# A change to a kernel

A Trainium2 kernel in raw Bass. Each change is traced through the code before it is run; then its result is given, and at the end why.

## The inputs

The reference program's inputs, by name, type and shape:

~~~text
L0_attn_x: float32 [8, 256, 128]
L0_attn_in_w: float32 [256, 128]
L0_attn_in_b: float32 [256]
L0_attn_conv_w: float32 [256, 1, 4]
L0_attn_conv_b: float32 [256]
L0_attn_xp_w: float32 [32, 256]
L0_attn_xp_b: float32 [32]
L0_attn_out_w: float32 [128, 16]
L0_attn_out_b: float32 [128]
L0_ffn_w1_w: float32 [512, 128]
L0_ffn_w1_s: float32 [512]
L0_ffn_w2_w: float32 [512, 128]
L0_ffn_w2_s: float32 [512]
L0_ffn_h1_w: float32 [512, 512]
L0_ffn_h1_s: float32 [512]
L0_ffn_h2_w: float32 [512, 512]
L0_ffn_h2_s: float32 [512]
L0_ffn_w3_w: float32 [128, 512]
L0_ffn_w3_s: float32 [128]
L1_attn_wq: float32 [128, 1024]
L1_attn_wk: float32 [128, 1024]
L1_attn_wv: float32 [128, 1024]
L1_attn_wo: float32 [1024, 128]
L1_attn_W1: float32 [16, 64, 64]
L1_attn_b1: float32 [16, 1, 64]
L1_attn_theta: float32 [16, 64, 1]
L1_attn_theta_bias: float32 [16, 1, 1]
L1_attn_alpha: float32 [64]
L1_attn_gamma: float32 [16, 1, 64]
L1_attn_beta: float32 [16, 1, 64]
L1_ffn_gate_w: float32 [8, 128]
L1_ffn_gate_b: float32 [8]
L1_ffn_w1: float32 [8, 128, 512]
L1_ffn_b1: float32 [8, 512]
L1_ffn_w2: float32 [8, 512, 128]
L1_ffn_b2: float32 [8, 128]
L1_ffn_sw1: float32 [128, 512]
L1_ffn_sb1: float32 [512]
L1_ffn_sw2: float32 [512, 128]
L1_ffn_sb2: float32 [128]
~~~

## The kernel

This version passes the check below. Parts that the changes do not touch are left out, as marked.

~~~python
from contextlib import ExitStack
import concourse.bass as bass
from concourse import mybir
F32 = mybir.dt.float32
F32R = mybir.dt.float32r
U32 = mybir.dt.uint32
ALU = mybir.AluOpType
ACT = mybir.ActivationFunctionType
AX_X = mybir.AxisListType.X
P = 128
BATCH, SEQ, D = 8, 256, 128
TOK = BATCH * SEQ
NB = 512
NBLK = TOK // NB
BPB = NB // SEQ
HID = 512
KC = HID // P
DI, NST, TAPS = 256, 16, 4
DC = DI // P
PAD = TAPS - 1
NH, HD, CH = 16, 64, 64
NCH = SEQ // CH
NQ = NH // 2
QD = NQ * HD
EXP = 8
NE = EXP + 1
NT = TOK // P
QUADS = 10
HALF = 32
SLOTS = QUADS * 4 * P
# ... lines 31 to 40 left out
M_CENTER, M_MEAN, M_NEG, M_IDENT = range(4)
class Signal:
    def __init__(self, sem, per):
        self.sem, self.per = sem, per
    def at(self, i, k):
        return i * self.per + (k + self.per)
    def before(self, i, k):
        return i * self.per + k
def build(nc, a, out):
    with ExitStack() as ctx:
        def sb(name, shape, dt=F32):
            return ctx.enter_context(nc.sbuf_tensor(name, shape, dt))
        def sem(name):
            return ctx.enter_context(nc.semaphore(name))
# ... lines 55 to 60 left out
        xn = sb("xn", [P, TOK])
        mats = sb("mats", [P, 4 * P])
        cols = sb("cols", [P, NCOLS])
        def mat(n):
            return mats[:, n * P:(n + 1) * P]
# ... lines 66 to 72 left out
        wq = sb("wq", [P, 2, NH * HD], F32R)
        wk = sb("wk", [P, 2, NH * HD], F32R)
        wt = sb("wt", [P, 2, NH * HD], F32R)
        sw1 = sb("sw1", [P, 2, HID], F32R)
        xb_s = sb("xb_s", [P, 2, NB], F32R)
        shift = sb("shift", [HALF + 1, NH * HD], F32R)
        both = sb("both", [HALF + 1, P], F32R)
        wo = sb("wo", [P, NQ, D])
        sw2 = sb("sw2", [P, KC, D])
        wtile = sb("wtile", [P, 3, 2, HID])
# ... lines 83 to 89 stand in the diff
        tile_e = sb("tile_e", [P, QUADS * 4], U32)
        mb2 = sb("mb2", [EXP, D])
        gw = sb("gw", [P, NH + EXP])
        w_th, gate_w = gw[:, 0:NH], gw[:, NH:NH + EXP]
        wqo = sb("wqo", [P, D])
# ... lines 95 to 101 stand in the diff
            used[0] += n
            assert used[0] <= 12288
            return work[:, used[0] - n:used[0]]
        hpad = cut(DC * BPB * (PAD + SEQ)).rearrange("p (c b s) -> p c b s", c=DC, b=BPB)
        conv = cut(DC * NB).rearrange("p (c n) -> p c n", c=DC)
        hs = cut(DC * NB).rearrange("p (c n) -> p c n", c=DC)
        u0 = cut(KC * NB).rearrange("p (c n) -> p c n", c=KC)
        g1 = cut(KC * NB).rearrange("p (c n) -> p c n", c=KC)
        g2 = u0
        ssm = cut(5 * NB).rearrange("p (c n) -> p c n", c=5)
        res = cut(NB)
# ... lines 113 to 116 left out
        xqT = cut(NQ * NB).rearrange("p (q n) -> p q n", q=NQ)
        hid = cut(KC * NB).rearrange("p (f n) -> p f n", f=KC)
        hidt = cut(2 * KC * P).rearrange("p (b f t) -> p b f t", b=2, f=KC)
        combT = l0[0:EXP, 5 * NH * HD:5 * NH * HD + NB]
        xh, gx, eg, esum, ktok = (l0[:, n * NH * HD:(n + 1) * NH * HD] for n in range(5))
# ... lines 122 to 150 left out
        rows, steps, ends, tiles, bases = (acc[:, 1536 + n:1536 + n + w] for n, w in (
# ... lines 152 to 154 left out
        share = small[:, 256:256 + 2 * NT]
        zeros = ybuf[:, 1, 0]
        ps = ctx.enter_context(nc.psum_tensor("ps", [P, 8 * NB], F32))
        def bank(n, rows=P, a0=0):
            return ps[a0:a0 + rows, n * NB:(n + 1) * NB]
# ... lines 160 to 163 left out
        ys_dram = nc.dram_tensor("ys_dram", (SLOTS, D), F32, kind="Internal").ap()
# ... lines 165 to 194 left out
            sem(n) for n in ("b_gate", "b_gz", "b_th", "b_idx", "b_comb", "b_ct", "b_ctc"))
        b_eta, c_st = sem("b_eta"), sem("c_st")
        b_xs = signal("b_xs", 2)
        x_st = sem("x_st")
        x_ld = sem("x_ld")
# ... lines 200 to 208 stand in the diff
        z_ve = signal("z_ve", 2 * NCH)
        z_r = signal("z_r", 2 * NCH)
        z_xh = signal("z_xh", 2 * NCH)
        z_eg = signal("z_eg", 2 * NCH)
        z_es = signal("z_es", 2 * NCH)
        q_pe = signal("q_pe", 2 * NCH)
        q_sq = signal("q_sq", 2 * NCH)
        q_ve = signal("q_ve", 2 * NCH)
        q_r = signal("q_r", 2 * NCH)
        q_n = signal("q_n", 2 * NCH)
        t_out = signal("t_out", 1)
        t_res = signal("t_res", 1)
        t_dma = sem("t_dma")
        b_step = sem("b_step")
        RING0 = 4
        ring = []
        def ring_pair(kind, i, c, who):
            ring.extend(((kind, i, (c, p)), who) for p in range(2))
        def ring_each(kind, i, who):
# ... lines 228 to 277 stand in the diff
        ring_no = {k: n for n, (k, _) in enumerate(ring)}
# ... lines 279 to 287 stand in the diff
            return t[:, :].rearrange("p (q h d) -> p h q d", h=2, d=HD)[:, p]
        def by_batch(t):
            return t.rearrange("p (b c k) -> p b c k", b=BPB, c=NCH)
        def by_chunk(t):
            return t.rearrange("p (c b k) -> p b c k", b=BPB, c=NCH)
        def over_d(t):
            return t.unsqueeze(2).to_broadcast([P, NQ, HD])
        def qd(t):
            return t.rearrange("p (q d) -> p q d", q=NQ)
        def blk(i):
            return bass.ds(i * NB, NB)
        block = ctx.enter_context(nc.Block())
        @block.sync
        def _(sp):
# ... lines 302 to 319 left out
            sp.dma_start(e_init[:, :], a["e_init"]).then_inc(ld_c, 16)
            sp.dma_start(wo[:, :, :], a["wo"]).then_inc(ld_c, 16)
            sp.dma_start(gg[:, :], a["gamma_row"].partition_broadcast(P)).then_inc(ld_c, 16)
            sp.dma_start(gb[:, :], a["beta_row"].partition_broadcast(P)).then_inc(ld_c, 16)
            sp.dma_start(wqT, a["wqT"]).then_inc(ld_c, 16)
            sp.dma_start(wkT, a["wkT"]).then_inc(ld_c, 16)
            sp.dma_start(sw2[:, :, :], a["mw2"][:, EXP * KC:, :]).then_inc(ld_m, 16)
            sp.dma_start(sw1_f, a["mw1"][:, EXP, :]).then_inc(ld_s, 16)
            sp.wait_ge(zeroed, 1)
            sp.dma_start(xs_dram.rearrange("(t p) d -> p t d", p=P),
                         zeros.unsqueeze(1).to_broadcast([P, SLOTS // P, D])).then_inc(z_st, 16)
# ... lines 331 to 336 left out
            def comb_of(i):
                if i:
                    sp.wait_ge(t_out.sem, t_out.at(i - 1, 1))
                sp.dma_start(combT[:, :].rearrange("e (j t) -> e j t", t=P),
                             comb_by_e[:, i * NCH:(i + 1) * NCH, :]).then_inc(b_cld.sem, 16)
            def slots_in(n):
                if n >= 2:
                    sp.wait_ge(r_act, taken_no["qt", n - 2, 0])
                sp.dma_start(xg[:, n % 2], xs_dram[n * 4 * P:(n + 1) * 4 * P].rearrange("(t p) d -> p t d", p=P))\
# ... lines 346 to 352 stand in the diff
                             a["mw2"].rearrange("p (e k) d -> p e k d", k=KC)[:, bass.ds(e, 1)]).then_inc(w_ld[k % 3], 16)
            comb_of(0)
            sp.wait_ge(b_bias, 1)
            sp.wait_ge(x_st, NBLK * 16)
            sp.dma_start(acc[:, :], x_dram).then_inc(x_ld, 16)
            sp.wait_ge(b_tile, 1)
            sp.wait_ge(x_sc, 2 * NT * 16)
# ... lines 360 to 362 left out
            slots_in(1)
            for k in range(4 * QUADS):
                n = k // 4
                if k + 3 < 4 * QUADS:
                    weights_in(k + 3)
# ... lines 368 to 381 stand in the diff
        def _(pool):
            pool.memset(eps_ln[:, 0:1], LN_EPS).then_inc(eps_set, 1)
            pool.memset(eps_ln[:, 1:2], TTT_EPS).then_inc(eps_set, 1)
            pool.memset(hpad[:, :, :, 0:PAD], 0.0).then_inc(pads_set, 1)
            pool.memset(small[:, 384:400], -0.5).then_inc(eps_set, 1)
# ... lines 387 to 394 left out
            done = [0]
            def step(ins):
                done[0] += 1
                ins.then_inc(p_pool, 1)
                pool.wait_ge(p_pool, done[0])
# ... lines 400 to 419 left out
            def split_tokens(i):
                pool.tensor_copy(xb_s[:, 0], xn[:, i * NB:(i + 1) * NB]).then_inc(b_xs.sem, 1)
# ... lines 422 to 424 left out
            def query_deviations(i, c):
                for p in range(2):
                    pool.wait_ge(q_ve.sem, q_ve.at(i, 2 * c + p + 1))
                    pool.tensor_tensor(small[:, 240 + 8 * p:248 + 8 * p], small[:, 224 + 8 * p:232 + 8 * p],
                                       small[:, 384:392], ALU.pow).then_inc(q_r.sem, 1)
            moved = {"out": 0, "in": 0}
            def scatter_rows(count):
                for _ in range(count):
                    s, j = divmod(moved["out"], NT)
                    moved["out"] += 1
                    if s == 0 and j == 0:
                        pool.wait_ge(z_st, 16)
                        pool.wait_ge(b_pos, 1)
                        pool.wait_ge(r_act, taken_no["x", 0, 3])
                    pool.indirect_dma_start(xs_dram, bass.IndirectOffsetOnAxis(
                        ap=pos[:, s * NT + j:s * NT + j + 1], axis=0), xtok[:, j, :], None).then_inc(x_sc, 16)
            def gather_rows(count):
                for _ in range(count):
                    b, k = divmod(moved["in"], 8)
                    moved["in"] += 1
                    at = (k % 2) * NT + b * 4 + k // 2
# ... lines 446 to 460 stand in the diff
                for c in range(NCH):
                    for p in range(2):
# ... lines 463 to 473 stand in the diff
        def _(pe):
            def layernorm(turn):
                base = turn * NBLK
                with pe.Fori(0, NBLK) as i:
                    pe.matmul(ps[:, bass.ds(i * 2 * NB, NB)], mat(M_CENTER), x_sb[:, blk(i)],
                              start=True, stop=True).then_inc(ln_centred, 1)
                for i in range(NBLK):
                    pe.wait_ge(ln_sq, i + base + 1)
                    for j in range(NB // P):
                        mm = pe.matmul(ps[:, bass.ds(i * 2 * NB + (NB + j), 1)],
                                       lsq[:, bass.ds(i * NB + j * P, P)], mats[:, M_MEAN * P:M_MEAN * P + 1],
                                       start=True, stop=True)
                    mm.then_inc(ln_var, 1)
# ... lines 487 to 494 left out
            with pe.Fori(0, NBLK) as i:
                for m in range(DC):
                    pe.wait_ge(a_g2.sem, a_g2.before(i, 2 + m + 1))
# ... lines 498 to 512 left out
                for k in range(KC):
                    pe.wait_ge(a_u.sem, a_u.at(i, k + 1))
                    for m in range(KC):
                        mm = pe.matmul(bank(2 + m), h1[:, k, m * P:(m + 1) * P], u0[:, k],
# ... lines 517 to 519 left out
                for k in range(KC):
                    pe.wait_ge(a_g1.sem, a_g1.at(i, k + 1))
                    for m in range(KC):
                        mm = pe.matmul(bank((6 + m) % 8), h2[:, k, m * P:(m + 1) * P], g1[:, k],
# ... lines 524 to 543 left out
            for q in range(NQ):
                mm = pe.matmul(bank(7)[:, NH:2 * NH].rearrange("p (h q) -> p q h", h=2)[:, q],
# ... lines 546 to 554 left out
            def free(kind, i, which):
                n = ring_no[kind, i, which]
                if n >= 3:
                    k, who = ring[n - 3]
                    pe.wait_ge(who, taken_no[k])
                return bank(ring_bank((kind, i, which)))
            def product(to, left, right, closed=True):
                for n, (l, r) in enumerate(((0, 0), (1, 0), (0, 1))):
                    mm = pe.matmul(to, left(l), right(r), start=(n == 0), stop=(closed and n == 2))
                return mm
            def project_keys(i):
                pe.wait_ge(b_xs.sem, b_xs.at(i, 2))
                for q in range(NQ):
                    product(free("k", i, q), lambda s: wk[:, s, q * P:(q + 1) * P],
                            lambda s: xb_s[:, s]).then_inc(r_pe, 1)
            def project_queries(i):
                for q in range(NQ):
                    product(free("q", i, q), lambda s: wq[:, s, q * P:(q + 1) * P],
                            lambda s: xb_s[:, s]).then_inc(r_pe, 1)
            def project_targets(i, c):
                for p in range(2):
                    to = free("t", i, (c, p))
                    product(to, lambda s: xb_s[:, s, c * P:(c + 1) * P], lambda s: by_parity(wt[:, s], p), False)
                    pe.matmul(to, both[:, :], by_parity(shift, p), start=False, stop=True).then_inc(r_pe, 1)
            def turn(kind, i, c, pair):
                for s in range(2):
                    to = free(kind, i, (c, s))
                    for n in range(4):
                        mm = pe.transpose(to[:, n * P:(n + 1) * P], pair(4 * s + n), mat(M_IDENT))
                    mm.then_inc(r_pe, 1)
# ... lines 585 to 589 left out
            def shared_up(i):
                for f in range(KC):
                    product(free("su", i, f), lambda s: sw1[:, s, f * P:(f + 1) * P],
                            lambda s: xb_s[:, s]).then_inc(r_pe, 1)
            def slots_turned(n):
                pe.wait_ge(xg_ld[n % 2], 16 * (n // 2 + 1))
                to = free("qt", n, 0)
# ... lines 597 to 638 stand in the diff
                    for q in range(NQ):
                        for b in range(BPB):
                            r = slice(64 * p, 64 * p + 64)
                            at = (to + p) * NB + q * HD
                            fr = c * P + b * CH
# ... lines 644 to 675 stand in the diff
                pe.wait_ge(r_act, taken_no["su", i, KC - 1])
                pe.wait_ge(ld_m, 16)
                pe.matmul(bank(7), wqo[:, :], xn[:, i * NB:(i + 1) * NB], start=True, stop=False)
# ... lines 679 to 696 stand in the diff
            mm.then_inc(b_gate, 1)
            for g in range(4):
                to = free("x", 0, g)
                for n in range(4):
                    mm = pe.transpose(to[:, n * P:(n + 1) * P], xn[:, (4 * g + n) * P:(4 * g + n + 1) * P],
                                      mat(M_IDENT))
                mm.then_inc(r_pe, 1)
# ... lines 704 to 706 left out
            pe.transpose(ps[:, NB:NB + P], comb_all, mat(M_IDENT)).then_inc(b_ct, 1)
            pe.wait_ge(b_mask, 1)
            pe.matmul(bank(2)[:, 0:P], lower, mask, start=True, stop=False)
            pe.matmul(bank(2)[:, 0:P], all_ones, ahead, start=False, stop=True)
            pe.matmul(bank(2)[:, P:P + EXP], all_ones, within.rearrange("p (e j) -> p e j", e=EXP)[:, :, NT - 1],
# ... lines 712 to 781 stand in the diff
                base = turn * NBLK
                with act.Fori(0, NBLK) as i:
                    act.wait_ge(ln_centred, i + base + 1)
                    act.activation(lsq[:, blk(i)], ps[:, bass.ds(i * 2 * NB, NB)],
                                   ACT.Square).then_inc(ln_sq, 1)
                with act.Fori(0, NBLK) as i:
                    act.wait_ge(ln_var, i + base + 1)
                    act.activation(dev[:, bass.ds(i * 4, 4)], ps[:, bass.ds(i * 2 * NB + NB, 4)],
                                   ACT.Sqrt, bias=eps_ln[:, 0:1]).then_inc(ln_sd, 1)
                with act.Fori(0, NBLK) as i:
                    act.wait_ge(ln_bc, i + base + 1)
                    act.activation(lsq[:, blk(i)], ps[:, bass.ds(i * 2 * NB + NB, NB)],
                                   ACT.Copy).then_inc(ln_rb, 1)
# ... lines 795 to 798 left out
            with act.Fori(0, NBLK) as i:
                for m in range(DC):
                    act.wait_ge(a_in.sem, a_in.at(i, m + 1))
                    act.wait_ge(a_conv.sem, a_conv.before(i, m + 1))
                    act.activation(hpad[:, m, :, PAD:PAD + SEQ], bank(m).rearrange("p (b s) -> p b s", b=BPB),
                                   ACT.Identity, bias=col("in_b", m)).then_inc(a_pad.sem, 1)
                for m in range(KC):
                    act.wait_ge(a_w12.sem, a_w12.at(i, m + 1))
                    if m == 0:
                        act.wait_ge(a_w3.sem, a_w3.before(i, 1))
                    act.activation(u0[:, m], bank((2 + 2 * m) % 8), ACT.Silu,
                                   scale=col("w1_s", m)).then_inc(a_silu.sem, 1)
# ... lines 811 to 829 left out
            def take(kind, i, which):
                act.wait_ge(r_pe, ring_no[kind, i, which] + 1)
                return bank(ring_bank((kind, i, which)))
            def keys_in(i):
                for q in range(NQ):
                    src = take("k", i, q)
# ... lines 836 to 838 left out
            def queries_in(i):
                for q in range(NQ):
                    src = take("q", i, q)
                    act.wait_ge(t_out.sem, t_out.before(i, 1))
                    act.activation(xqT[:, q], src, ACT.Copy).then_inc(r_act, 1)
            def keys_by_token(i, c):
                for p in range(2):
                    src = take("kt", i, (c, p))
                    if c or i:
                        act.wait_ge(r_pe, ring_no["w", i if c else i - 1, ((c or NCH) - 1, 1)] + 1)
                    act.activation(ktok[:, p * QD:(p + 1) * QD], src, ACT.Copy).then_inc(r_act, 1)
            def queries_turned(i, c):
                for s in range(2):
                    act.activation(xqT[:, 4 * s:4 * s + 4, c * P:(c + 1) * P],
                                   take("v", i, (c, s)).rearrange("p (q t) -> p q t", q=4),
                                   ACT.Copy).then_inc(r_act, 1)
            def key_squares(i, c):
                for p in range(2):
                    act.wait_ge(z_pe.sem, z_pe.at(i, 2 * c + p + 1))
                    act.wait_ge(z_eg.sem, z_eg.at(i, 2 * c) if c else z_eg.before(i, 2 * NCH))
                    act.activation(sq[:, p * QD:(p + 1) * QD], bank(p), ACT.Square).then_inc(z_sq.sem, 1)
            def query_squares(i, c):
                for p in range(2):
                    act.wait_ge(q_pe.sem, q_pe.at(i, 2 * c + p + 1))
                    act.activation(sq2[:, p * QD:(p + 1) * QD], bank(2 + p), ACT.Square)\
                        .then_inc(q_sq.sem, 1)
            def shared_gelus(i):
                act.wait_ge(t_out.sem, t_out.before(i, 1))
                for f in range(KC):
                    act.activation(hid[:, f], take("su", i, f), ACT.Gelu,
                                   bias=col("b1", EXP * KC + f)).then_inc(r_act, 1)
# ... lines 870 to 899 stand in the diff
                    src = take("t", i, (c, p))
                    if c >= 2:
                        act.wait_ge(z_eg.sem, z_eg.at(i, 2 * c - 2))
                    else:
                        act.wait_ge(z_eg.sem, z_eg.before(i, 2 * NCH - 2 + 2 * c))
                    act.activation(ttok[:, c % 2, p * QD:(p + 1) * QD], src, ACT.Copy).then_inc(r_act, 1)
            act.wait_ge(b_gz, 1)
            act.activation(route, route, ACT.Tanh, scale=0.5).then_inc(b_th, 1)
# ... lines 908 to 937 stand in the diff
                targets_in(i, 2)
                key_squares(i, 2)
# ... lines 940 to 969 stand in the diff
            def layernorm(turn):
                base = turn * NBLK
                with dve.Fori(0, NBLK) as i:
                    dve.wait_ge(ln_sd, i + base + 1)
                    d = dev[:, bass.ds(i * 4, 4)]
                    dve.reciprocal(d, d).then_inc(ln_rs, 1)
                    dve.wait_ge(ln_rs, i + base + 1)
                    for j in range(NB // P):
                        ins = ts(lsq[:, bass.ds(i * NB + j * P, P)], mat(M_IDENT), dev[:, bass.ds(i * 4 + j, 1)],
                                 float(P), ALU.mult, ALU.mult)
                    ins.then_inc(ln_dg, 1)
# ... lines 981 to 991 left out
            with dve.Fori(0, NBLK) as i:
# ... lines 993 to 996 left out
                for m in range(DC):
# ... lines 998 to 1001 left out
                    for t in range(1, TAPS):
                        dve.wait_ge(a_step, i * (DC * (TAPS - 1)) + (m * (TAPS - 1) + t))
                        ins = stt(o, hpad[:, m, :, t:t + SEQ], col("conv_w", m * TAPS + t), o, ALU.mult, ALU.add)
# ... lines 1005 to 1069 left out
            def take(kind, i, which):
                dve.wait_ge(r_pe, ring_no[kind, i, which] + 1)
                return bank(ring_bank((kind, i, which)))
# ... lines 1073 to 1098 left out
            def add_routed(i):
                dve.wait_ge(f_pe, i + 1)
                dve.wait_ge(t_res.sem, t_res.at(i, 1))
                o = by_batch(acc[:, i * NB:(i + 1) * NB])
                tt(o, by_chunk(bank(7)), o, ALU.add).then_inc(f_res, 1)
# ... lines 1104 to 1240 left out
            def tile_tables():
# ... lines 1242 to 1253 left out
                for f in range(KC):
                    ins = tt(t4[:, :, f], by_tile(matched),
                             col("b1", 0, EXP * KC).rearrange("p (e f) -> p f e", f=KC)[:, f].unsqueeze(1)
                             .to_broadcast([P, 4 * QUADS, EXP]), ALU.mult)
                link(ins)
                dve.tensor_reduce(b1t[:, :], table.rearrange("p (t e) -> p t e", e=EXP), AX_X, ALU.add)\
                    .then_inc(b_bias, 1)
            key_variances(0, 0)
            for i in range(NBLK):
                for c in range(NCH):
                    past = (i, c - 1) if c else (i - 1, NCH - 1)
                    older = (i, c - 2) if c >= 2 else (i - 1, NCH - 2 + c)
                    if older[0] >= 0:
                        normalise_queries(*older)
# ... lines 1268 to 1273 stand in the diff
                    if past[0] >= 0 and c < NCH - 1:
# ... lines 1275 to 1282 stand in the diff
            query_variances(NBLK - 1, 3)
# ... lines 1284 to 1290 stand in the diff
    from concourse.bass_utils import run_bass_kernel_spmd as run
    v = {k: np.ascontiguousarray(x) for k, x in v.items()}
    def A(n):
        return v["L0_attn_" + n]
    def M(n):
# ... lines 1296 to 1325 left out
        at, n = COLS[name]
# ... lines 1327 to 1336 left out
    e_init = np.zeros((P, NH * HD), f)
    e_init[0] = e_init[64] = T("b1").reshape(NH * HD)
# ... lines 1339 to 1362 left out
~~~

## The check

Each version is built for the chip and then run in the instruction-level simulator with its race detector on. The run must end, and the outputs must be finite and agree with the reference within bounds. A version can fail by a data race, a semaphore race, a deadlock, NaN or inf, wrong values, a read of memory that it has not written, or a refusal by the build. The simulator fills memory that was never written with NaN and refuses most reads of bytes that still belong to an earlier tile.

## Change 1, to the kernel above

~~~diff
--- before.py
+++ after.py
@@ -83,7 +83,7 @@
         xg = sb("xg", [P, 2, 4, D])
         xgT = sb("xgT", [P, 2, NB])
         ybuf = sb("ybuf", [P, 2, 4, D])
-        got = sb("got", [P, 2, 8, D])
+        got = sb("got", [P, NBLK, 8, D])
         acc = sb("acc", [P, TOK])
         b1t = sb("b1t", [P, QUADS * 4 * KC])
         pos = sb("pos", [P, 2 * NT], U32)
@@ -95,7 +95,7 @@
         w_init = sb("w_init", [P, QD])
         e_init = sb("e_init", [P, NH * HD])
         gg = sb("gg", [P, NH * HD])
-        gb = sb("gb", [P, NH * HD])
+        gb = got[:, 0].rearrange("p k d -> p (k d)")
         work = sb("work", [P, 12288])
         used = [0]
         def cut(n):
@@ -200,9 +200,9 @@
         b_cld = signal("b_cld", 16)
         b_mask, b_rank, b_pos, b_tile, b_bias = (sem(n) for n in ("b_mask", "b_rank", "b_pos", "b_tile", "b_bias"))
         zeroed, z_st = sem("zeroed"), sem("z_st")
-        x_sc, g_ld = sem("x_sc"), [sem("g_ld0"), sem("g_ld1")]
+        x_sc, g_ld = sem("x_sc"), [sem("g_ld" + str(b)) for b in range(NBLK)]
         xg_ld, w_ld, y_st = ([sem(n + str(m)) for m in range(k)] for n, k in (("xg_ld", 2), ("w_ld", 3), ("y_st", 2)))
-        d_pe, y_ev, g_sc, f_pe, f_res = (sem(n) for n in ("d_pe", "y_ev", "g_sc", "f_pe", "f_res"))
+        g_sc, f_pe, f_res = (sem(n) for n in ("g_sc", "f_pe", "f_res"))
         r_pe, r_act, r_dve = sem("r_pe"), sem("r_act"), sem("r_dve")
         z_pe = signal("z_pe", 2 * NCH)
         z_sq = signal("z_sq", 2 * NCH)
@@ -228,50 +228,63 @@
             ring.extend(((kind, i, q), who) for q in range(NQ))
         def ring_shared(i):
             ring.extend((("su", i, f), r_act) for f in range(KC))
-        def ring_quad(n):
-            ring.append((("qt", n, 0), r_act))
-        def ring_tiles(n, *which):
-            ring.extend((("mu", n, t), r_act) for t in which)
-        def quads(i):
-            return range(5 * i - 5, 5 * i) if 0 < i < NBLK - 1 else ()
+        TILES = 4 * QUADS
+        STEPS = {(0, 3): 5, (1, 0): 5, (1, 1): 2, (1, 2): 6, (1, 3): 5,
+                 (2, 0): 5, (2, 1): 2, (2, 2): 6, (2, 3): 5, (3, 0): 1}
+        assert sum(STEPS.values()) == TILES + 2
+        def steps_before(i, c):
+            return sum(n for at, n in STEPS.items() if at < (i, c))
+        def steps_of(i, c, a, z):
+            n, at = STEPS.get((i, c), 0), steps_before(i, c)
+            return range(at + min(a, n), at + min(z, n))
+        def ring_tiles(steps):
+            for k in steps:
+                if k == 0:
+                    ring.append((("qt", 0, 0), r_act))
+                if k >= 2:
+                    ring.append((("y", k - 2, 0), r_act))
+                if (k + 1) % 4 == 0 and k + 1 < TILES:
+                    ring.append((("qt", (k + 1) // 4, 0), r_act))
+                if k < TILES:
+                    ring.append((("mu", k, 0), r_act))
         ring.extend((("x", 0, g), r_act) for g in range(4))
         ring_each("k", 0, r_act)
         ring_pair("t", 0, 0, r_act)
         for i in range(NBLK):
-            qs = quads(i)
             ring_pair("kt", i, 0, r_act)
             if i:
                 ring_pair("v", i - 1, 2, r_act)
+            ring_tiles(steps_of(i, 0, 0, 3))
             ring_pair("t", i, 1, r_act)
             if i == 0:
                 ring_shared(0)
-            if qs:
-                ring_quad(qs[0])
-                ring_tiles(qs[0], 0, 1, 2, 3)
+            ring_tiles(steps_of(i, 0, 3, 9))
             ring_pair("w", i, 0, r_dve)
             ring_pair("kt", i, 1, r_act)
             if i:
                 ring_pair("v", i - 1, 3, r_act)
+            ring_tiles(steps_of(i, 1, 0, 1))
             ring_each("q", i, r_act)
+            ring_tiles(steps_of(i, 1, 1, 9))
             ring_pair("t", i, 2, r_act)
             ring_pair("w", i, 1, r_dve)
             ring_pair("kt", i, 2, r_act)
             if i:
                 ring_shared(i)
+            ring_tiles(steps_of(i, 2, 0, 1))
             ring_pair("v", i, 0, r_act)
-            for n in qs[1:3]:
-                ring_quad(n)
-                ring_tiles(n, 0, 1, 2, 3)
+            ring_tiles(steps_of(i, 2, 1, 4))
             ring_pair("t", i, 3, r_act)
+            ring_tiles(steps_of(i, 2, 4, 9))
             ring_pair("w", i, 2, r_dve)
             ring_pair("kt", i, 3, r_act)
             ring_pair("v", i, 1, r_act)
-            for n in qs[3:5]:
-                ring_quad(n)
-                ring_tiles(n, 0, 1, 2, 3)
+            ring_tiles(steps_of(i, 3, 0, 3))
             if i + 1 < NBLK:
                 ring_each("k", i + 1, r_act)
+                ring_tiles(steps_of(i, 3, 3, 4))
                 ring_pair("t", i + 1, 0, r_act)
+            ring_tiles(steps_of(i, 3, 4, 9))
             ring_pair("w", i, 3, r_dve)
         ring_pair("v", NBLK - 1, 2, r_act)
         ring_pair("v", NBLK - 1, 3, r_act)
@@ -279,9 +292,7 @@
         taken_no = {}
         for s in (r_act, r_dve):
             taken_no.update({k: n + 1 for n, k in enumerate(k for k, who in ring if who is s)})
-        bank7 = [("y", 0), ("out", 0), *(("y", n) for n in range(1, 6)), ("out", 1),
-                 *(("y", n) for n in range(6, QUADS)), ("out", 2), ("fin", 0), ("fin", 1), ("fin", 2),
-                 ("out", 3), ("fin", 3)]
+        bank7 = [("out", 0), ("out", 1), ("out", 2), ("fin", 0), ("fin", 1), ("fin", 2), ("out", 3)]
         def ring_bank(key):
             return RING0 + ring_no[key] % 3
         def by_parity(t, p):
@@ -346,7 +357,7 @@
                     .then_inc(xg_ld[n % 2], 16)
             def weights_in(k):
                 if k >= 3:
-                    sp.wait_ge(d_pe, k - 2)
+                    sp.wait_ge(r_pe, ring_no["y", k - 3, 0] + 1)
                 e = sp.value_load(tile_e[0:1, k:k + 1], min_val=0, max_val=EXP - 1)
                 sp.dma_start(wtile[:, k % 3, 0], a["mw1"][:, bass.ds(e, 1), :]).then_inc(w_ld[k % 3], 16)
                 sp.dma_start(wtile[:, k % 3, 1].rearrange("p (k d) -> p k d", d=D),
@@ -368,14 +379,17 @@
                 if k % 4 == 0 and n + 2 < QUADS:
                     slots_in(n + 2)
                 if k % 4 == 3:
-                    sp.wait_ge(y_ev, n + 1)
+                    sp.wait_ge(r_act, taken_no["y", 4 * n + 3, 0])
                     sp.dma_start(ys_dram[n * 4 * P:(n + 1) * 4 * P].rearrange("(t p) d -> p t d", p=P),
                                  ybuf[:, n % 2]).then_inc(y_st[n % 2], 16)
-                    if n in (0, 5):
+                    if n in (0, 4):
                         comb_of(1 if n == 0 else 2)
             comb_of(3)
             for i in range(NBLK):
-                sp.wait_ge(f_res, i + 1)
+                if i + 1 < NBLK:
+                    sp.wait_ge(f_res, i + 1)
+                else:
+                    sp.wait_ge(t_res.sem, t_res.at(i, 1))
                 sp.dma_start(out[:, i * NB:(i + 1) * NB], acc[:, i * NB:(i + 1) * NB]).then_inc(t_dma, 16)
             sp.wait_ge(t_dma, NBLK * 16)
         @block.gpsimd
@@ -446,15 +460,13 @@
                     if k == 0 and b == 0:
                         for n in range(2):
                             pool.wait_ge(y_st[n], QUADS // 2 * 16)
-                    if k == 0 and b >= 2:
-                        pool.wait_ge(f_pe, b - 1)
-                    pool.indirect_dma_start(got[:, b % 2, k, :], None, ys_dram, bass.IndirectOffsetOnAxis(
-                        ap=pos[:, at:at + 1], axis=0)).then_inc(g_ld[b % 2], 16)
-            def rows(i, count):
+                    pool.indirect_dma_start(got[:, b, k, :], None, ys_dram, bass.IndirectOffsetOnAxis(
+                        ap=pos[:, at:at + 1], axis=0)).then_inc(g_ld[b], 16)
+            def rows(i, c):
                 if i == 0:
-                    scatter_rows(min(count, 2 * NT - moved["out"]))
+                    scatter_rows((12, 12, 8, 0)[c])
                 if i == NBLK - 1:
-                    gather_rows(8)
+                    gather_rows((0, 12, 12, 8)[c])
             pool.wait_ge(ln_out.sem, ln_out.at(2 * NBLK - 1, 1))
             split_tokens(0)
             for i in range(NBLK):
@@ -463,11 +475,13 @@
                         pool.wait_ge(z_ve.sem, z_ve.at(i, 2 * c + p + 1))
                         pool.tensor_tensor(small[:, 16 + 8 * p:24 + 8 * p], small[:, 8 * p:8 * p + 8],
                                            small[:, 384:392], ALU.pow).then_inc(z_r.sem, 1)
-                    rows(i, 10)
+                    if c == NCH - 1:
+                        query_deviations(i, c - 1)
+                    rows(i, c)
                     if c == NCH - 2 and i + 1 < NBLK:
                         pool.wait_ge(r_pe, ring_no["t", i, (NCH - 1, 1)] + 1)
                         split_tokens(i + 1)
-                    if c or i:
+                    if c < NCH - 1 and (c or i):
                         query_deviations(*((i, c - 1) if c else (i - 1, NCH - 1)))
             query_deviations(NBLK - 1, NCH - 1)
         @block.tensor
@@ -597,42 +611,41 @@
                 for t in range(4):
                     mm = pe.transpose(to[:, t * P:(t + 1) * P], xg[:, n % 2, t], mat(M_IDENT))
                 mm.then_inc(r_pe, 1)
-            def tiles_up(n, *which):
-                for t in which:
-                    k = 4 * n + t
-                    pe.wait_ge(r_act, taken_no["qt", n, 0])
-                    pe.wait_ge(w_ld[k % 3], 32 * (k // 3 + 1))
-                    to = free("mu", n, t)
-                    for f in range(KC):
-                        mm = pe.matmul(to[:, f * P:(f + 1) * P], wtile[:, k % 3, 0, f * P:(f + 1) * P],
-                                       xgT[:, n % 2, t * P:(t + 1) * P], start=True, stop=True)
-                    mm.then_inc(r_pe, 1)
-            def tiles_down(n, *which):
-                for t in which:
-                    k = 4 * n + t
-                    if t == 0:
-                        bank7_free("y", n)
-                    pe.wait_ge(r_act, taken_no["mu", n, t])
-                    for f in range(KC):
-                        mm = pe.matmul(bank(7)[:, t * P:(t + 1) * P], hidt[:, k % 2, f],
-                                       wtile[:, k % 3, 1, f * P:(f + 1) * P], start=(f == 0), stop=(f == KC - 1))
-                    mm.then_inc(d_pe, 1)
+            def tile_up(k):
+                n, t = divmod(k, 4)
+                pe.wait_ge(r_act, taken_no["qt", n, 0])
+                pe.wait_ge(w_ld[k % 3], 32 * (k // 3 + 1))
+                to = free("mu", k, 0)
+                for f in range(KC):
+                    mm = pe.matmul(to[:, f * P:(f + 1) * P], wtile[:, k % 3, 0, f * P:(f + 1) * P],
+                                   xgT[:, n % 2, t * P:(t + 1) * P], start=True, stop=True)
+                mm.then_inc(r_pe, 1)
+            def tile_down(k):
+                pe.wait_ge(r_act, taken_no["mu", k, 0])
+                to = free("y", k, 0)
+                for f in range(KC):
+                    mm = pe.matmul(to[:, 0:P], hidt[:, k % 2, f], wtile[:, k % 3, 1, f * P:(f + 1) * P],
+                                   start=(f == 0), stop=(f == KC - 1))
+                mm.then_inc(r_pe, 1)
+            def tiles(steps):
+                for k in steps:
+                    if k == 0:
+                        slots_turned(0)
+                    if k >= 2:
+                        tile_down(k - 2)
+                    if (k + 1) % 4 == 0 and k + 1 < TILES:
+                        slots_turned((k + 1) // 4)
+                    if k < TILES:
+                        tile_up(k)
             def bank7_free(kind, n):
                 at = bank7.index((kind, n))
                 if at:
                     who, k = bank7[at - 1]
-                    if who == "y":
-                        pe.wait_ge(y_ev, k + 1)
-                    elif who == "out":
+                    if who == "out":
                         pe.wait_ge(t_res.sem, t_res.at(k, 1))
                     else:
                         pe.wait_ge(f_res, k + 1)
             def through(to, x, w, i, c, done, first):
-                for p in range(2):
-                    if not first:
-                        pe.wait_ge(z_es.sem, z_es.at(i, 2 * c + p + 1) if done is q_pe else z_es.at(i, 2 * c + p - 1))
-                    pe.matmul(bank(to + p), mat(M_NEG), by_parity(e_init if first else esum, p), start=True, stop=False,
-                              skip_group_check=True)
                 if not first:
                     pe.wait_ge(r_dve, taken_no["w", i, (c if done is q_pe else c - 1, 1)])
                 for p in range(2):
@@ -644,32 +657,41 @@
                             mm = pe.matmul(ps[64 * b:64 * b + 64, at:at + HD], x[r, q, fr:fr + CH],
                                            w(r, b, q), start=False, stop=True, skip_group_check=True)
                     mm.then_inc(done.sem, 1)
+            def key_bias(i, c, p):
+                if c:
+                    pe.wait_ge(z_es.sem, z_es.at(i, 2 * c + p - 1))
+                else:
+                    pe.wait_ge(z_xh.sem, z_xh.before(i, 2 * NCH))
+                pe.matmul(bank(p), mat(M_NEG), by_parity(esum if c else e_init, p), start=True, stop=False,
+                          skip_group_check=True)
             def keys_through(i, c):
                 if c:
                     through(0, xkT, lambda r, b, q: wst[r, b, q * HD:(q + 1) * HD], i, c, z_pe, False)
                 else:
                     pe.wait_ge(r_act, taken_no["k", i, NQ - 1])
-                    pe.wait_ge(z_xh.sem, z_xh.before(i, 2 * NCH))
                     through(0, xkT, lambda r, b, q: w_init[r, q * HD:(q + 1) * HD], i, c, z_pe, True)
             def queries_through(i, c):
                 pe.wait_ge(q_n.sem, q_n.at(i, 2 * c) if c else q_n.before(i, 2 * NCH))
                 if c == 0:
                     pe.wait_ge(r_act, taken_no["q", i, NQ - 1])
+                pe.wait_ge(z_es.sem, z_es.at(i, 2 * c + 2))
+                for p in range(2):
+                    pe.matmul(bank(2 + p), mat(M_NEG), by_parity(esum, p), start=True, stop=False,
+                              skip_group_check=True)
                 through(2, xqT, lambda r, b, q: wst[r, b, q * HD:(q + 1) * HD], i, c, q_pe, False)
             def updates(i, c):
                 pe.wait_ge(r_act, taken_no["kt", i, (c, 1)])
                 to = [free("w", i, (c, b)) for b in range(BPB)]
-                for p in range(2):
-                    pe.wait_ge(z_eg.sem, z_eg.at(i, 2 * c + p + 1))
-                    for b in range(BPB):
-                        for q in range(NQ):
+                pe.wait_ge(z_eg.sem, z_eg.at(i, 2 * c + 2))
+                for b in range(BPB):
+                    for q in range(NQ):
+                        for p in range(2):
                             r = slice(64 * b, 64 * b + 64)
                             nat = slice((2 * q + p) * HD, (2 * q + p + 1) * HD)
                             mm = pe.matmul(to[b][64 * p:64 * p + 64, q * HD:(q + 1) * HD],
                                            ktok[r, nat], eg[r, nat], start=True, stop=True,
                                            skip_group_check=True)
-                        if p:
-                            mm.then_inc(r_pe, 1)
+                    mm.then_inc(r_pe, 1)
             def project_out(i):
                 bank7_free("out", i)
                 pe.wait_ge(b_cld.sem, b_cld.at(i, 16))
@@ -679,18 +701,22 @@
                 pe.matmul(bank(7), mb2[:, :], combT[:, :], start=False, stop=False)
                 for f in range(KC):
                     pe.matmul(bank(7), sw2[:, f], hid[:, f], start=False, stop=False)
-            def project_rest(i):
-                pe.wait_ge(r_act, taken_no["v", i, (NCH - 1, 1)])
+            def project_rest(i, a, z):
+                pe.wait_ge(r_act, taken_no["v", i, (z - 1, 1)])
                 for q in range(NQ):
-                    mm = pe.matmul(bank(7), wo[:, q], xqT[:, q], start=False, stop=(q == NQ - 1))
-                mm.then_inc(t_out.sem, 1)
+                    mm = pe.matmul(bank(7)[:, a * P:z * P], wo[:, q], xqT[:, q, a * P:z * P], start=False,
+                                   stop=(q == NQ - 1))
+                if z == NCH:
+                    mm.then_inc(t_out.sem, 1)
+            def routed_rows(b, first):
+                pe.wait_ge(g_sc, b + 1)
+                for k in range(8):
+                    mm = pe.matmul(bank(7)[:, k // 2 * P:(k // 2 + 1) * P], got[:, b, k], mat(M_IDENT),
+                                   start=(first and k % 2 == 0), stop=(first and k % 2 == 1))
+                return mm
             def routed_out(b):
                 bank7_free("fin", b)
-                pe.wait_ge(g_sc, b + 1)
-                for k in range(8):
-                    mm = pe.matmul(bank(7)[:, k // 2 * P:(k // 2 + 1) * P], got[:, b % 2, k], mat(M_IDENT),
-                                   start=(k % 2 == 0), stop=(k % 2 == 1))
-                mm.then_inc(f_pe, 1)
+                routed_rows(b, True).then_inc(f_pe, 1)
             for j in range(NT):
                 mm = pe.matmul(ps[:, j * (NH + EXP):(j + 1) * (NH + EXP)], xn[:, j * P:(j + 1) * P], gw[:, :],
                                start=True, stop=True)
@@ -712,70 +738,76 @@
                       start=True, stop=True).then_inc(b_rank, 1)
             pe.wait_ge(b_gz, 1)
             pe.wait_ge(b_ctc, 1)
+            for p in range(2):
+                key_bias(0, 0, p)
             keys_through(0, 0)
-            def quad(n):
-                slots_turned(n)
-                tiles_up(n, 0, 1)
-                tiles_down(n, 0)
-                tiles_up(n, 2)
-                tiles_down(n, 1)
-                tiles_up(n, 3)
-                tiles_down(n, 2, 3)
+            def to_next(i, c):
+                key_bias(i, c + 1, 0)
+                updates(i, c)
+                key_bias(i, c + 1, 1)
+                keys_through(i, c + 1)
             for i in range(NBLK):
-                qs = quads(i)
                 turn_keys(i, 0)
                 if i:
                     turn_queries(i - 1, 2)
+                tiles(steps_of(i, 0, 0, 1))
+                if i:
                     queries_through(i - 1, NCH - 1)
+                tiles(steps_of(i, 0, 1, 3))
                 project_targets(i, 1)
                 if i == 0:
                     shared_up(0)
-                if qs:
-                    quad(qs[0])
+                tiles(steps_of(i, 0, 3, 9))
                 if i:
                     project_out(i - 1)
-                updates(i, 0)
-                keys_through(i, 1)
+                to_next(i, 0)
                 turn_keys(i, 1)
                 if i:
                     turn_queries(i - 1, 3)
-                    project_rest(i - 1)
+                tiles(steps_of(i, 1, 0, 1))
+                if i:
+                    project_rest(i - 1, 0, NCH)
                 project_queries(i)
+                tiles(steps_of(i, 1, 1, 9))
                 queries_through(i, 0)
                 project_targets(i, 2)
-                updates(i, 1)
-                keys_through(i, 2)
+                to_next(i, 1)
                 turn_keys(i, 2)
                 if i:
                     shared_up(i)
+                tiles(steps_of(i, 2, 0, 1))
                 turn_queries(i, 0)
                 queries_through(i, 1)
-                for n in qs[1:3]:
-                    quad(n)
+                tiles(steps_of(i, 2, 1, 4))
                 if i == NBLK - 1:
                     routed_out(0)
                 project_targets(i, 3)
-                updates(i, 2)
-                keys_through(i, 3)
+                tiles(steps_of(i, 2, 4, 9))
+                to_next(i, 2)
                 turn_keys(i, 3)
                 turn_queries(i, 1)
+                tiles(steps_of(i, 3, 0, 1))
                 queries_through(i, 2)
-                for n in qs[3:5]:
-                    quad(n)
+                tiles(steps_of(i, 3, 1, 3))
                 if i == NBLK - 1:
                     routed_out(1)
                 if i + 1 < NBLK:
                     project_keys(i + 1)
+                    tiles(steps_of(i, 3, 3, 4))
                     project_targets(i + 1, 0)
+                    for p in range(2):
+                        key_bias(i + 1, 0, p)
                     keys_through(i + 1, 0)
+                tiles(steps_of(i, 3, 4, 9))
                 updates(i, 3)
             turn_queries(NBLK - 1, 2)
             queries_through(NBLK - 1, 3)
             routed_out(2)
             project_out(NBLK - 1)
+            routed_rows(NBLK - 1, False)
+            project_rest(NBLK - 1, 0, 3)
             turn_queries(NBLK - 1, 3)
-            project_rest(NBLK - 1)
-            routed_out(NBLK - 1)
+            project_rest(NBLK - 1, 3, NCH)
         @block.scalar
         def _(act):
             def layernorm(turn):
@@ -870,30 +902,38 @@
             def slots_back(n):
                 src = take("qt", n, 0)
                 if n >= 2:
-                    act.wait_ge(r_pe, ring_no["mu", n - 2, 3] + 1)
+                    act.wait_ge(r_pe, ring_no["mu", 4 * n - 5, 0] + 1)
                 act.activation(xgT[:, n % 2], src, ACT.Copy).then_inc(r_act, 1)
-            def tile_gelus(n, *which):
-                for t in which:
-                    k = 4 * n + t
-                    src = take("mu", n, t)
+            def tile_gelus(k):
+                src = take("mu", k, 0)
+                if k == 0:
+                    act.wait_ge(b_bias, 1)
+                if k >= 2:
+                    act.wait_ge(r_pe, ring_no["y", k - 2, 0] + 1)
+                for f in range(KC):
+                    ins = act.activation(hidt[:, k % 2, f], src[:, f * P:(f + 1) * P], ACT.Gelu,
+                                         bias=b1t[:, k * KC + f:k * KC + f + 1])
+                ins.then_inc(r_act, 1)
+            def tile_back(k):
+                n, t = divmod(k, 4)
+                if n >= 2 and t == 0:
+                    act.wait_ge(y_st[n % 2], n // 2 * 16)
+                act.activation(ybuf[:, n % 2, t], take("y", k, 0)[:, 0:P], ACT.Copy).then_inc(r_act, 1)
+            def tiles(steps):
+                for k in steps:
                     if k == 0:
-                        act.wait_ge(b_bias, 1)
+                        slots_back(0)
                     if k >= 2:
-                        act.wait_ge(d_pe, k - 1)
-                    for f in range(KC):
-                        ins = act.activation(hidt[:, k % 2, f], src[:, f * P:(f + 1) * P], ACT.Gelu,
-                                             bias=b1t[:, k * KC + f:k * KC + f + 1])
-                    ins.then_inc(r_act, 1)
-            def tiles_back(n):
-                act.wait_ge(d_pe, 4 * n + 4)
-                if n >= 2:
-                    act.wait_ge(y_st[n % 2], n // 2 * 16)
-                act.activation(ybuf[:, n % 2].rearrange("p t d -> p (t d)"), bank(7), ACT.Copy).then_inc(y_ev, 1)
+                        tile_back(k - 2)
+                    if (k + 1) % 4 == 0 and k + 1 < TILES:
+                        slots_back((k + 1) // 4)
+                    if k < TILES:
+                        tile_gelus(k)
             def rows_scaled(b):
-                act.wait_ge(g_ld[b % 2], (b // 2 + 1) * 8 * 16)
+                act.wait_ge(g_ld[b], 8 * 16)
                 for k in range(8):
                     at = (k % 2) * NT + b * 4 + k // 2
-                    ins = act.activation(got[:, b % 2, k], got[:, b % 2, k], ACT.Identity, scale=share[:, at:at + 1])
+                    ins = act.activation(got[:, b, k], got[:, b, k], ACT.Identity, scale=share[:, at:at + 1])
                 ins.then_inc(g_sc, 1)
             def targets_in(i, c):
                 for p in range(2):
@@ -908,30 +948,29 @@
             for g in range(4):
                 act.activation(xtok[:, 4 * g:4 * g + 4].rearrange("p t d -> p (t d)"), take("x", 0, g),
                                ACT.Copy).then_inc(r_act, 1)
-            def quad(n):
-                slots_back(n)
-                tile_gelus(n, 0, 1, 2, 3)
-                tiles_back(n)
             keys_in(0)
             targets_in(0, 0)
             act.wait_ge(b_ctc, 1)
             key_squares(0, 0)
             for i in range(NBLK):
-                qs = quads(i)
                 keys_by_token(i, 0)
                 if i:
                     queries_turned(i - 1, 2)
+                tiles(steps_of(i, 0, 0, 1))
+                if i:
                     query_squares(i - 1, NCH - 1)
+                tiles(steps_of(i, 0, 1, 3))
                 targets_in(i, 1)
                 if i == 0:
                     shared_gelus(0)
-                if qs:
-                    quad(qs[0])
+                tiles(steps_of(i, 0, 3, 9))
                 key_squares(i, 1)
                 keys_by_token(i, 1)
                 if i:
                     queries_turned(i - 1, 3)
+                tiles(steps_of(i, 1, 0, 1))
                 queries_in(i)
+                tiles(steps_of(i, 1, 1, 9))
                 if i == 0:
                     act.wait_ge(c_st, 16)
                 query_squares(i, 0)
@@ -940,30 +979,33 @@
                 keys_by_token(i, 2)
                 if i:
                     shared_gelus(i)
+                tiles(steps_of(i, 2, 0, 1))
                 queries_turned(i, 0)
                 query_squares(i, 1)
-                for n in qs[1:3]:
-                    quad(n)
+                tiles(steps_of(i, 2, 1, 4))
                 if i == NBLK - 1:
                     rows_scaled(0)
                 targets_in(i, 3)
+                tiles(steps_of(i, 2, 4, 9))
                 key_squares(i, 3)
                 keys_by_token(i, 3)
                 queries_turned(i, 1)
+                tiles(steps_of(i, 3, 0, 1))
                 query_squares(i, 2)
-                for n in qs[3:5]:
-                    quad(n)
+                tiles(steps_of(i, 3, 1, 3))
                 if i == NBLK - 1:
                     rows_scaled(1)
                 if i + 1 < NBLK:
                     keys_in(i + 1)
+                    tiles(steps_of(i, 3, 3, 4))
                     targets_in(i + 1, 0)
                     key_squares(i + 1, 0)
+                tiles(steps_of(i, 3, 4, 9))
             queries_turned(NBLK - 1, 2)
             query_squares(NBLK - 1, 3)
             rows_scaled(2)
+            rows_scaled(3)
             queries_turned(NBLK - 1, 3)
-            rows_scaled(3)
         @block.vector
         def _(dve):
             tt, ts, stt = dve.tensor_tensor, dve.tensor_scalar, dve.scalar_tensor_tensor
@@ -1268,6 +1310,8 @@
                     gradients(i, c, past)
                     if i == 0 and c == 0:
                         tile_tables()
+                    if i == NBLK - 1 and c >= 2:
+                        add_routed(c - 2)
                     if c == NCH - 1 and i + 1 < NBLK:
                         key_variances(i + 1, 0)
                     weights(i, c)
@@ -1275,8 +1319,6 @@
                         query_variances(*past)
                     if c == 1 and i:
                         finish(i - 1)
-                    if i == NBLK - 1 and c >= 2:
-                        add_routed(c - 2)
                     if c < NCH - 1:
                         key_variances(i, c + 1)
             normalise_queries(NBLK - 1, 2)
@@ -1284,7 +1326,6 @@
             normalise_queries(NBLK - 1, 3)
             add_routed(2)
             finish(NBLK - 1)
-            add_routed(NBLK - 1)
 def kernel(**v):
     import numpy as np
     import concourse.bacc as bacc
~~~

### Trace

1. Hunks in order.
 - `got` grows from 2 to `NBLK`=4 slots (+8 KiB per partition).
 - `gb` becomes a view of `got[:, 0]` (−4 KiB).
 - `g_ld` becomes four semaphores; `d_pe` and `y_ev` go.
 - The ring (banks 4 to 6) now holds `qt`, `mu` and a new `y` entry, spread by `STEPS`. `bank7` loses the `y` entries and ("fin", 3).
 - SP: `weights_in` waits on ring entry `y`. The store waits on `taken_no["y", 4n+3, 0]`. `comb_of` is called after n in (0, 4). The last output waits on `t_res`.
 - Pool: scatter 12/12/8/0, gather 0/12/12/8; `query_deviations` moves for c=3.
 - PE: `tile_up`, `tile_down`, `tiles`, `key_bias`, `to_next`; `updates` is reordered; `project_rest` is split; `routed_rows` joins the open bank 7 group.
 - ACT: `tile_gelus`, `tile_back`, `tiles`, `rows_scaled` per slot.
 - DVE: `add_routed` comes before `weights`; the last `add_routed` is gone.

2. Shapes of `gb`. `got[:, 0]` is [P, 8, 128], so the view is [P, 1024] = NH*HD, and the `partition_broadcast` load fits. Gathers into `got[:, 0]` begin only at block 3, c=1. The readers of `gb` stand in left-out lines, so whether one is still live then cannot be settled. Net growth is 4 KiB and the total cannot be formed.

3. Step numbering. The sum of STEPS is 5+5+2+6+5+5+2+6+5+1 = 42 = 40+2, so the assert holds. Steps per place: (0,3) 0–4; (1,0) 5–9; (1,1) 10–11; (1,2) 12–17; (1,3) 18–22; (2,0) 23–27; (2,1) 28–29; (2,2) 30–35; (2,3) 36–40; (3,0) 41.

4. Do ring, PE and ACT agree in order? For block 1, c=0 the ring has kt, v, steps 5–7, t, steps 8–9, w. PE has `turn_keys`, `turn_queries`, step 5, `queries_through`, steps 6–7, `project_targets`, steps 8–9, `to_next`. ACT has the same sequence around `query_squares`. Within a step all three use qt0, y(k−2), qt, mu. The other chunks match as well, including `steps_of(i, 3, 3, 4)` between k and t. `free` waits three entries back, and those are always earlier in both programs.

5. `key_bias` ahead of `updates`. Does bank p still have a reader? For c>0 it waits `z_es.at(i, 2c+p-1)`, chunk c−1's increment for that p. By the signal names that follows the xh read of bank p, but the DVE lines are left out. For c=0 it waits `z_xh.before(i, 2 * NCH)`, as `keys_through` did. Each `start=True` covers all 512 columns of its bank before the `start=False` products, and `updates` in between writes only ring banks. That matches the Trainium skill's PSUM page, where `first_mm` clears one bank over the written quadrants.

6. `updates` increments `r_pe` once per b after all q and both p, still two increments in ring order.

7. `add_routed(0)` now precedes DVE `weights(3, 2)`. Could it wait on something behind w? PE issues `routed_out(0)` before `to_next(3, 2)`. `bank7_free("fin", 0)` waits `t_res` of block 2, from `finish(2)` at (3,1), earlier on DVE. `rows_scaled(0)` also precedes `targets_in(3, 3)` on ACT. No cycle arises here by itself.

8. SP's loop. SP is one in-order stream. Its body at k is: `weights_in(k + 3)`; slots at k%4==0; at k%4==3 wait for y(4n+3), store, and after n=0 call `comb_of(1)`.
 - At k=3, weights 0 to 6 have been issued (`weights_in(6)` is the latest, waiting on y3's ring entry in `r_pe`).
 - The store wait is `taken_no["y", 3, 0]`. y3 is produced in step 5, at (1,0), by PE `tile_down(3)`, and taken by ACT `tile_back(3)`. It is reached.
 - `comb_of(1)` then runs `sp.wait_ge(t_out.sem, t_out.at(i - 1, 1))` with i=1, so `t_out.at(0, 1)` = 0+1+1 = 2.

9. What does 2 on `t_out` mean? ACT's `shared_gelus(0)` waits `t_out.before(0, 1)` = 1 before any projection has finished, so the semaphore stands at 1 at the start under the `Signal` scheme. Value 2 is therefore the first real increment. The printed increment is `mm.then_inc(t_out.sem, 1)` in `project_rest`, when `z == NCH`. For block 0 that call is `project_rest(i - 1, 0, NCH)` at i=1, after `tiles(steps_of(i, 1, 0, 1))`.

10. What must PE finish before that call? `tiles(steps_of(1, 0, 0, 1))` is [5], `steps_of(1, 0, 1, 3)` is [6, 7], `steps_of(1, 0, 3, 9)` is [8, 9], and `steps_of(1, 1, 0, 1)` is [10].
 - Step 5 ends in `tile_up(5)`, waiting `w_ld[2]` for 64: weights 2 and 5, issued.
 - Step 6 ends in `tile_up(6)`, `w_ld[0]` for 96: weights 0, 3 and 6, issued.
 - Step 7 does `tile_down(5)`, `slots_turned(2)`, then `tile_up(7)`, which runs `pe.wait_ge(w_ld[k % 3], 32 * (k // 3 + 1))`: `w_ld[1]` for 96, so weights 1, 4 and 7.

11. Who issues weight 7? Only `weights_in(k + 3)` at SP k=4, behind `comb_of(1)`. `w_ld[1]` stands at 64 and cannot reach 96. SP waits for `t_out` = 2; PE stops in step 7 and never reaches `project_rest(0, ...)`. Could another queue load weight 7? `weights_in` is an SP function, and the printed loop hands it k=7 only at that trip. Could `slots_turned(2)` add a second block? `slots_in(2)` was issued at k=0, so it only needs its DMA. The cycle stands on `w_ld[1]`.

12. Was this pairing sound before? Block 1 then ran only quad 0 (weights 0 to 3) ahead of `project_rest(0)`, and the remaining quads after it, so `comb_of(1)` behind n=0 was reachable. The new STEPS put tiles up to 10 ahead of it. The same shape repeats at n=4: after y19, weights reach 22, `comb_of(2)` waits for `project_rest(1)`, and steps 23 to 28 stand before that.

13. Last block. `project_out(3)` opens bank 7 and `routed_rows(3, False)` adds with `start=False`. Its column slices lie inside the group's first matmul, so the bits are set. `project_rest(3, 0, 3)` and then (3, 4) cover the rest. For the bits this is consistent, though not reached.

14. Weighing. The cycle SP `comb_of(1)` → `t_out` → PE step 7 → `w_ld[1]` → SP is met on every schedule, since both streams are in order and each blocks on the other. The unseen readers of `gb` and the space total are only possible concerns, and the `gb` overwrite would come much later, in block 3. The forecast is a deadlock early in block 1.

Verdict before the run: it deadlocks (chance of passing: 4 in 100).

### Result

The version deadlocked.

~~~text
DeadlockException: Deadlock detected!
simulate(): machine quiescent with 29 timeline(s) still parked — deadlock:
  core 0 I-1026: parked on SemWait { wait: SyncWait { sync_type: semaphore, id: 187, ant_name: Some("q_ve"), wait_mode: sem_ge_imm, wait_value: Some(15), wait_reg: None }, receive_overhead_ns: 35 }
  core 0 I-2381: parked on SemWait { wait: SyncWait { sync_type: semaphore, id: 168, ant_name: Some("w_ld1"), wait_mode: sem_ge_imm, wait_value: Some(96), wait_reg: None }, receive_overhead_ns: 12 }
  core 0 I-260: parked on SemWait { wait: SyncWait { sync_type: semaphore, id: 190, ant_name: Some("t_out"), wait_mode: sem_ge_imm, wait_value: Some(2), wait_reg: None }, receive_overhead_ns: 0 }
[cut]
~~~

## Why change 1 failed

Another version passed the same check. Against the failing version:

~~~diff
--- before.py
+++ after.py
@@ -382,8 +382,8 @@
                     sp.wait_ge(r_act, taken_no["y", 4 * n + 3, 0])
                     sp.dma_start(ys_dram[n * 4 * P:(n + 1) * 4 * P].rearrange("(t p) d -> p t d", p=P),
                                  ybuf[:, n % 2]).then_inc(y_st[n % 2], 16)
-                    if n in (0, 4):
-                        comb_of(1 if n == 0 else 2)
+                    if n in (3, 7):
+                        comb_of(1 if n == 3 else 2)
             comb_of(3)
             for i in range(NBLK):
                 if i + 1 < NBLK:
@@ -697,22 +697,23 @@
                 pe.wait_ge(b_cld.sem, b_cld.at(i, 16))
                 pe.wait_ge(r_act, taken_no["su", i, KC - 1])
                 pe.wait_ge(ld_m, 16)
-                pe.matmul(bank(7), wqo[:, :], xn[:, i * NB:(i + 1) * NB], start=True, stop=False)
-                pe.matmul(bank(7), mb2[:, :], combT[:, :], start=False, stop=False)
+                pe.matmul(bank(7), wqo[:, :], xn[:, i * NB:(i + 1) * NB], start=True, stop=False, skip_group_check=True)
+                pe.matmul(bank(7), mb2[:, :], combT[:, :], start=False, stop=False, skip_group_check=True)
                 for f in range(KC):
-                    pe.matmul(bank(7), sw2[:, f], hid[:, f], start=False, stop=False)
+                    pe.matmul(bank(7), sw2[:, f], hid[:, f], start=False, stop=False, skip_group_check=True)
             def project_rest(i, a, z):
                 pe.wait_ge(r_act, taken_no["v", i, (z - 1, 1)])
                 for q in range(NQ):
                     mm = pe.matmul(bank(7)[:, a * P:z * P], wo[:, q], xqT[:, q, a * P:z * P], start=False,
-                                   stop=(q == NQ - 1))
+                                   stop=(q == NQ - 1),
+                                   skip_group_check=True)
                 if z == NCH:
                     mm.then_inc(t_out.sem, 1)
             def routed_rows(b, first):
                 pe.wait_ge(g_sc, b + 1)
                 for k in range(8):
                     mm = pe.matmul(bank(7)[:, k // 2 * P:(k // 2 + 1) * P], got[:, b, k], mat(M_IDENT),
-                                   start=(first and k % 2 == 0), stop=(first and k % 2 == 1))
+                                   start=(first and k % 2 == 0), stop=(first and k % 2 == 1), skip_group_check=not first)
                 return mm
             def routed_out(b):
                 bank7_free("fin", b)
~~~

SP and PE wait on each other. SP runs `if n in (0, 4):` and calls `comb_of(1)` after the store of quad 0 (tiles 0 to 3), at k=3. That call waits `t_out.at(0, 1)`, which is 0·1 + (1 + 1) = 2, so it needs `project_rest(0, 0, NCH)`.

The new `STEPS` put steps 5 to 10 ahead of that call on PE. Step 7 runs `tile_up(7)`, which waits `w_ld[1]` for 32·(7//3 + 1) = 96: weights 1, 4 and 7. Weight 7 comes from `weights_in(k + 3)` at k=4, behind the blocked `comb_of(1)`, so `w_ld1` stays at 64. The message shows both waits, `t_out` 2 and `w_ld1` 96. The parked `q_ve` 15 is likely a bystander: Pool waits for variances behind PE's stalled work.

In the kernel before the change only quad 0 preceded `project_rest(0)`, and only quads 0 to 5 preceded `project_rest(1)`, which protected `n in (0, 5)`.

The repair's `if n in (3, 7):` cures it. At k=15 SP first needs y15 (step 17), after `project_rest(0)`; at k=31 it needs y31 (step 33), after `project_rest(1)`, which follows step 28. The `skip_group_check` arguments do not touch these waits.

The rule comes from the code and the message. The Trainium skill's page on debugging hangs names unsatisfiable semaphore waits as a cause, so a chip would hang too (not run).

The trace in hindsight. Steps 8 to 11 decided it: SP at `t_out` 2, PE at `w_ld[1]` 96, weight 7 behind `comb_of(1)`. Both values are in the message. 

Step 12's second instance also recounts: at n=4 the weights reach 22, while `project_rest(1)` follows step 28 and step 23 needs weight 23; no run reached it. The passing version has neither cycle.

Step 2 on `gb` and step 5 on bank readers leaned on left-out lines; the failing run does not settle them, and the passing version, which keeps those lines, raised no objection in the simulator. Step 9's starting value of 1 was inferred from `before(0, 1)`. Step 13 did not ask about the check that `skip_group_check` skips, where the repair adds flags; their need is not shown.

To carry over. When work is moved earlier on one in-order queue, list which loads it needs and check that the queue issuing them is not already parked on a signal that comes after that work. Here that means comparing weight number 7 with the trip at which `comb_of(1)` blocks SP.
